# Reordering of weight preparation, prologue and last-tile work across the engines in a hand-synchronised expert and FFN kernel

A Trainium2 kernel in raw Bass, reviewed for correctness before it was run.

## The reference

~~~python
import numpy as np
import jax
import jax.numpy as jnp
def _softmax(x, axis=-1):
    return jax.nn.softmax(x, axis=axis)
def _gelu(x):
    return jax.nn.gelu(x, approximate=True)
def _silu(x):
    return jax.nn.silu(x)
def _sigmoid(x):
    return jax.nn.sigmoid(x)
def _layernorm(x, axis=-1, eps=1e-05):
    m = jnp.mean(x, axis=axis, keepdims=True)
    v = jnp.var(x, axis=axis, keepdims=True)
    return (x - m) / jnp.sqrt(v + eps)
def _scatter_add(tgt, idx, src, axis=0):
    return tgt.at[idx].add(src)
def _segment_sum(src, seg, n):
    return jax.ops.segment_sum(src, seg, n)
kernel_name = 'mk_xattn_ffn_d1_seqx_r4_04f980'
def setup_inputs(seed: int=0):
    np.random.seed(seed)
    _w = jnp.asarray
    def _rec_inputs():
        import jax
        import jax.numpy as jnp
        _rk = jax.random.key(seed)
        x = -0.000125 + 0.9999 * jax.random.normal(jax.random.fold_in(_rk, 1), (4, 512, 512), jnp.float32)
        _lenS = 512 - jax.random.randint(jax.random.fold_in(_rk, 7), (4,), 0, max(1, 512 // 4) + 1, jnp.int32)
        _lenS2 = 512 - jax.random.randint(jax.random.fold_in(_rk, 8), (4,), 0, max(1, 512 // 4) + 1, jnp.int32)
        itok_BxS_13_99985 = jax.random.randint(jax.random.fold_in(_rk, 11), (4, 512), 13, 99986, jnp.int32)
        _ctx_2048P = jax.random.normal(jax.random.fold_in(_rk, 12), (4, 16, 512), jnp.float32)
        _ctx_2048c = jax.random.dirichlet(jax.random.fold_in(_rk, 512), 0.3 * jnp.ones((16,), jnp.float32), (4, 512))
        _ctx_2048t = jnp.einsum('bsk,bkd->bsd', _ctx_2048c, _ctx_2048P)
        _ctx_2048t = _ctx_2048t * jax.lax.rsqrt(jnp.mean(jnp.square(_ctx_2048t)) + 1e-12) * 0.953939
        ctx_2048 = 6.82029e-06 + 0.0200006 * (_ctx_2048t + 0.3 * jax.random.normal(jax.random.fold_in(_rk, 612), (4, 512, 512), jnp.float32))
        return (x, itok_BxS_13_99985, ctx_2048)
    x, itok_BxS_13_99985, ctx_2048 = _rec_inputs()
    def _L0_xattn_setup():
        import jax, jax.numpy as jnp
        import numpy as np
        B, S, D = (4, 1024, 512)
        E = 4
        F = 2048 // E
        VOCAB = 25000
        key = jax.random.key(seed)
        k1, k2, k3, k4, k5 = jax.random.split(key, 5)
        hidden_states = jax.random.normal(k1, (B, S, D), dtype=jnp.float32)
        token_ids = jax.random.randint(k2, (B, S), 0, VOCAB, dtype=jnp.int64)
        Wg = jax.random.normal(k3, (E, F, D), dtype=jnp.float32) * 0.02
        Wu = jax.random.normal(k4, (E, F, D), dtype=jnp.float32) * 0.02
        Wd = jax.random.normal(k5, (E, D, F), dtype=jnp.float32) * 0.02
        return {'hidden_states': hidden_states, 'token_ids': token_ids, 'Wg': Wg, 'Wu': Wu, 'Wd': Wd}
    _L0_xattn_all = _L0_xattn_setup()
    _L0_xattn_in = {k: v for k, v in _L0_xattn_all.items() if k in ()}
    del _L0_xattn_all
    def _L0_ffn_setup():
        import jax, jax.numpy as jnp
        import numpy as np
        def binarize_weight(w):
            alpha = jnp.mean(jnp.abs(w), axis=tuple(range(1, w.ndim)), keepdims=True)
            bw = jnp.where(w >= 0, 1.0, -1.0) * alpha
            return jax.lax.stop_gradient(bw - w) + w
        key = jax.random.key(seed)
        k1, k2, k3 = jax.random.split(key, 3)
        in_features, out_features = (512, 512)
        x = jax.random.normal(k1, (8, 512, in_features), dtype=jnp.float32)
        std = np.sqrt(2.0 / out_features).astype(np.float32)
        weight = jax.random.normal(k2, (out_features, in_features), dtype=jnp.float32) * std
        bias = jax.random.normal(k3, (out_features,), dtype=jnp.float32) * 0.01
        return {'x': x, 'weight': weight, 'bias': bias}
    _L0_ffn_all = _L0_ffn_setup()
    _L0_ffn_in = {k: v for k, v in _L0_ffn_all.items() if k in ('weight', 'bias')}
    del _L0_ffn_all
    return {'x': x, 'itok_BxS_13_99985': itok_BxS_13_99985, 'ctx_2048': ctx_2048, 'L0_ffn_weight': _L0_ffn_in['weight'], 'L0_ffn_bias': _L0_ffn_in['bias']}
def reference(x, itok_BxS_13_99985, ctx_2048, L0_ffn_weight, L0_ffn_bias):
    import jax
    import jax.numpy as jnp
    def _L0_xattn_ref(hidden_states, token_ids, Wg, Wu, Wd):
        import jax, jax.numpy as jnp
        import numpy as np
        B, S, D = (4, 1024, 512)
        E = 4
        F = 2048 // E
        VOCAB = 25000
        tokens_per_expert = VOCAB // E
        tid = jnp.clip(token_ids, 0, VOCAB - 1)
        expert_ids = jnp.minimum(tid // tokens_per_expert, E - 1)
        out = jnp.zeros_like(hidden_states)
        for e in range(E):
            g = jax.nn.silu(jnp.einsum('bsd,fd->bsf', hidden_states, Wg[e]))
            u = jnp.einsum('bsd,fd->bsf', hidden_states, Wu[e])
            y = jnp.einsum('bsf,df->bsd', g * u, Wd[e])
            out = jnp.where((expert_ids == e)[..., None], y, out)
        return out
    def _L0_ffn_ref(x, weight, bias):
        import jax, jax.numpy as jnp
        import numpy as np
        def binarize_weight(w):
            alpha = jnp.mean(jnp.abs(w), axis=tuple(range(1, w.ndim)), keepdims=True)
            bw = jnp.where(w >= 0, 1.0, -1.0) * alpha
            return jax.lax.stop_gradient(bw - w) + w
        bw = binarize_weight(weight)
        return jnp.einsum('bsi,oi->bso', x, bw) + bias
    x = x + _L0_xattn_ref(_layernorm(x, axis=-1), itok_BxS_13_99985, ctx_2048, ctx_2048, ctx_2048)
    x = x + _L0_ffn_ref(_layernorm(x, axis=-1), L0_ffn_weight, L0_ffn_bias)
    return x
_drawn_inputs = setup_inputs
def setup_inputs(seed=0):
    import zlib
    import numpy as np
    out = dict(_drawn_inputs(seed))
    spreads = {}
    factors = {'L0_ffn_bias': 8.0}
    for name, (base, spread) in spreads.items():
        noise = np.random.default_rng([zlib.crc32(name.encode()), seed]).standard_normal(out[name].shape)
        drawn = base * np.exp(spread * noise) if base else spread * noise
        out[name] = jnp.asarray(drawn.astype(out[name].dtype))
    for name, factor in factors.items():
        out[name] = (out[name] * factor).astype(out[name].dtype)
    return out
~~~

## The kernel before

This version passed the check below.

~~~python
from contextlib import ExitStack
import concourse.bass as bass
from concourse import mybir
P = 128
D = 512
KD = D // P
E = 4
VOCAB = 25000
PER_EXPERT = VOCAB // E
T = 4 * 512
NC = T // P
NT = NC + E - 1
NTP = NT + 1
EPS = 1e-5
POOL_CHUNKS = 4
LOOP_FROM, LOOP_TO = 4, NT - 3
LAST = NT + 2
def xattn_ffn(nc, x, token_ids, ctx_w, weight, bias, out):
    f32, f32r, f16, i32 = mybir.dt.float32, mybir.dt.float32r, mybir.dt.float16, mybir.dt.int32
    ALU, ACT, AX = mybir.AluOpType, mybir.ActivationFunctionType, mybir.AxisListType
    ctx = ExitStack()
    with ctx:
        def sb(name, shape, dt=f32):
            return ctx.enter_context(nc.sbuf_tensor(name, shape, dt))
        def sem(name):
            return ctx.enter_context(nc.semaphore(name))
        def bank(name):
            return ctx.enter_context(nc.psum_tensor(name, [P, D], f32))
        ps_hT, ps_z, ps_gT, ps_y = bank("ps_hT"), bank("ps_z"), bank("ps_gT"), bank("ps_y")
        ps_h2T, ps_m = bank("ps_h2T"), bank("ps_m")
        ps_prep = [bank("ps_prep0"), bank("ps_prep1")]
        ps_rank, ps_chunk_sum, ps_total, ps_slot = ps_y[:, 0:E * NC], ps_m[:, 0:1], ps_h2T[:, 0:E], ps_hT[:, 0:NTP]
        nat = sb("nat", [P, E + 1, KD, D])
        ct_hi = sb("ct_hi", [P, E * KD * D], f32r)
        ct_lo = sb("ct_lo", [P, E * KD * D], f32r)
        half_sign = sb("half_sign", [P, KD, D], f32r)
        alpha2 = sb("alpha2", [P, D])
        bias_bc = sb("bias_bc", [P, D])
        ident = sb("ident", [P, P])
        ones = sb("ones", [P, P])
        before = sb("before", [P, P], f16)
        ones_col = sb("ones_col", [P, 2], f16)
        chunk_before = sb("chunk_before", [P, E, NC], f16)
        chunk_of = sb("chunk_of", [P, E], f16)
        iota_lane = sb("iota_lane", [P, P], f16)
        iota_tile = sb("iota_tile", [P, NTP])
        iota_128 = sb("iota_128", [P, NC])
        token_no = sb("token_no", [P, NC])
        dropped = sb("dropped", [P, 1])
        minus_half = sb("minus_half", [P, 1])
        tid = sb("tid", [P, NC], i32)
        reached = sb("reached", [P, E + 1, NC])
        onehot = sb("onehot", [P, 2 * E, NC], f16)
        chunk_sum = sb("chunk_sum", [P, P], f16)
        full = sb("full", [P, E, NC])
        tiles_of = sb("tiles_of", [P, E])
        tile_from = sb("tile_from", [P, E])
        rank = sb("rank", [P, E, NC])
        rank1 = sb("rank1", [P, E, NC])
        slot = sb("slot", [P, NC], i32)
        lane_i, tile_i = sb("lane_i", [P, NC], i32), sb("tile_i", [P, NC], i32)
        lane, tile = sb("lane", [P, NC]), sb("tile", [P, NC])
        lane_hot = sb("lane_hot", [P, NC, P], f16)
        tile_hot = sb("tile_hot", [P, NC, NTP])
        tile_val = sb("tile_val", [P, NC, NTP], f16)
        is_empty = sb("is_empty", [P, NTP])
        gather_idx = sb("gather_idx", [P, NTP], i32)
        scatter_idx = sb("scatter_idx", [P, NTP], i32)
        at_least_e = sb("at_least_e", [P, E - 1, NTP])
        expert_of = sb("expert_of", [P, NTP], i32)
        xs = sb("xs", [P, NT * D])
        bn1, bn2 = sb("bn1", [P, 6]), sb("bn2", [P, 6])
        mv1, mv2 = sb("mv1", [P, 2]), sb("mv2", [P, 2])
        var1, var2 = sb("var1", [P, 1]), sb("var2", [P, 1])
        rs1, rs2 = sb("rs1", [P, 1]), sb("rs2", [P, 1])
        nm1, nm2 = sb("nm1", [P, 1]), sb("nm2", [P, 1])
        h, h2 = sb("h", [P, D]), sb("h2", [P, D])
        hT_hi, hT_lo = sb("hT_hi", [P, D], f32r), sb("hT_lo", [P, D], f32r)
        silu, gu = sb("silu", [P, D]), sb("gu", [P, D])
        gT_hi, gT_lo = sb("gT_hi", [P, D], f32r), sb("gT_lo", [P, D], f32r)
        h2T_hi, h2T_lo = sb("h2T_hi", [P, D], f32r), sb("h2T_lo", [P, D], f32r)
        scaled = sb("scaled", [P, D])
        row_abs = sb("row_abs", [P, KD])
        abs_bc = sb("abs_bc", [P, KD, P])
        out_rows = [sb("out_rows0", [P, D]), sb("out_rows1", [P, D])]
        out_idx = [sb("out_idx0", [P, 1], i32), sb("out_idx1", [P, 1], i32)]
        s_stats1, s_const1, s_h = sem("s_stats1"), sem("s_const1"), sem("s_h")
        s_hT_ps, s_hT_hi, s_hT_lo = sem("s_hT_ps"), sem("s_hT_hi"), sem("s_hT_lo")
        s_z, s_silu, s_gu = sem("s_z"), sem("s_silu"), sem("s_gu")
        s_gT_ps, s_gT_hi, s_gT_lo = sem("s_gT_ps"), sem("s_gT_hi"), sem("s_gT_lo")
        s_y, s_x1, s_stats2, s_const2, s_h2 = sem("s_y"), sem("s_x1"), sem("s_stats2"), sem("s_const2"), sem("s_h2")
        s_h2T_ps, s_h2T_hi, s_h2T_lo = sem("s_h2T_ps"), sem("s_h2T_hi"), sem("s_h2T_lo")
        s_m, s_scaled, s_xb, s_out = sem("s_m"), sem("s_scaled"), sem("s_xb"), sem("s_out")
        s_bn1, s_bn2 = sem("s_bn1"), sem("s_bn2")
        s_var1, s_rs1 = sem("s_var1"), sem("s_rs1")
        s_var2, s_rs2 = sem("s_var2"), sem("s_rs2")
        s_out_idx = sem("s_out_idx")
        s_scattered = [sem("s_scattered0"), sem("s_scattered1")]
        EARLY = LOOP_FROM + 3
        s_x = [sem(f"s_rows{j}") for j in range(EARLY)]
        s_x_rest = sem("s_rows_rest")
        s_tid, s_bias = sem("s_tid"), sem("s_bias")
        s_nat = [sem(f"s_nat{w}") for w in range(E + 1)]
        s_ident, s_mask0, s_masks, s_iotas = sem("s_ident"), sem("s_mask0"), sem("s_masks"), sem("s_iotas")
        s_prep_ps, s_prep_hi, s_prep_lo = sem("s_prep_ps"), sem("s_prep_hi"), sem("s_prep_lo")
        s_row_abs, s_abs_bc, s_alpha_ps, s_alpha = sem("s_row_abs"), sem("s_abs_bc"), sem("s_alpha_ps"), sem("s_alpha")
        s_lane_hot = sem("s_lane_hot")
        s_table = sem("s_table")
        s_waited = sem("s_waited")
        s_route = sem("s_route")
        s_onehot_ps, s_rank_ps, s_slot_ps = sem("s_onehot_ps"), sem("s_rank_ps"), sem("s_slot_ps")
        s_gather_idx, s_scatter_idx, s_expert = sem("s_gather_idx"), sem("s_scatter_idx"), sem("s_expert")
        R = {name: n + 1 for n, name in enumerate((
            "zeroed", "reached0", "reached_end", "reached1", "reached2", "reached3", "onehot", "chunk_sum",
            "full", "tiles0", "tiles_of", "from0", "from1", "from2", "from3", "shifted", "masked", "slot",
            "lane_i", "tile_i", "lane", "tile", "lane_hot", "tile_hot", "tile_val", "empty", "at_least"))}
        WEIGHT = E
        PREPS = {0: WEIGHT, 1: 2, 2: 3}
        FIRST_HALF, SECOND_HALF = range(KD // 2), range(KD // 2, KD)
        prep_order = [(w, k) for w in (0, 1, *PREPS.values()) for k in range(KD)]
        prep_no = {wk: n for n, wk in enumerate(prep_order)}
        def prep_bank(n):
            return [ps_prep[0], ps_prep[1], ps_z, ps_gT][n] if n < KD else ps_prep[n % 2]
        def prep_bank_free(n):
            return 0 if n < KD else n - 3 if n < KD + 2 else n - 1
        def tile_of(buf, j):
            return buf[:, bass.ds(j * D, D)]
        def has(j):
            return not isinstance(j, int) or 0 <= j < NT
        def at_least(eng, s, n):
            if not isinstance(n, int) or n > 0:
                eng.wait_ge(s, n)
        def waited(eng):
            eng.sem_inc(s_waited, 1)
        def iterate(eng, body):
            for i in range(0, LOOP_FROM):
                body(i)
            with eng.Fori(LOOP_FROM, LOOP_TO) as i:
                body(i)
            for i in range(LOOP_TO, LAST + 1):
                body(i)
        block = ctx.enter_context(nc.Block())
        @block.sync
        def _(sp):
            sp.dma_start(tid[:], token_ids.rearrange("(p c) -> p c", p=P)).then_inc(s_tid, 16)
            for w in (0, 1, WEIGHT, 2, 3):
                if w == 2:
                    sp.wait_ge(s_x[2], 16)
                src = weight if w == WEIGHT else ctx_w[w]
                sp.dma_start(nat[:, w], src.rearrange("(b p) d -> p b d", p=P)).then_inc(s_nat[w], 16)
            sp.dma_start(bias_bc[:], bias.partition_broadcast(P)).then_inc(s_bias, 16)
        @block.gpsimd
        def _(pool):
            g = nc.gpsimd
            g.memset(ident[:], 0.0).then_inc(s_mask0, 1)
            g.memset(before[:], 1.0).then_inc(s_mask0, 1)
            g.memset(chunk_before[:], 1.0).then_inc(s_mask0, 1)
            g.memset(chunk_of[:], 1.0).then_inc(s_mask0, 1)
            g.memset(ones_col[:], 1.0).then_inc(s_masks, 1)
            g.memset(minus_half[:], -0.5).then_inc(s_masks, 1)
            pool.wait_ge(s_mask0, 4)
            g.affine_select(out=before[:], in_=before[:], compare_op=ALU.is_gt, fill=0.0, base=0,
                            pattern=[[1, P]], channel_multiplier=-1).then_inc(s_masks, 1)
            g.affine_select(out=chunk_before[:], in_=chunk_before[:], compare_op=ALU.is_gt, fill=0.0, base=0,
                            pattern=[[NC, E], [1, NC]], channel_multiplier=-1).then_inc(s_mask0, 1)
            g.affine_select(out=chunk_of[:], in_=chunk_of[:], compare_op=ALU.is_ge, fill=0.0, base=0,
                            pattern=[[-NC, E]], channel_multiplier=1).then_inc(s_mask0, 1)
            g.affine_select(out=ident[:], in_=ident[:], compare_op=ALU.not_equal, fill=1.0, base=0,
                            pattern=[[-1, P]], channel_multiplier=1).then_inc(s_ident, 1)
            pool.wait_ge(s_mask0, 6)
            g.affine_select(out=chunk_before[:], in_=chunk_before[:], compare_op=ALU.is_ge, fill=0.0, base=0,
                            pattern=[[-NC, E], [0, NC]], channel_multiplier=1).then_inc(s_masks, 1)
            g.affine_select(out=chunk_of[:], in_=chunk_of[:], compare_op=ALU.is_ge, fill=0.0, base=NC - 1,
                            pattern=[[NC, E]], channel_multiplier=-1).then_inc(s_masks, 1)
            g.iota(iota_128[:], pattern=[[P, NC]], base=0, channel_multiplier=0,
                   allow_small_or_imprecise_dtypes=True).then_inc(s_iotas, 1)
            g.iota(iota_lane[:], pattern=[[1, P]], base=0, channel_multiplier=0,
                   allow_small_or_imprecise_dtypes=True).then_inc(s_iotas, 1)
            g.iota(iota_tile[:], pattern=[[1, NTP]], base=0, channel_multiplier=0,
                   allow_small_or_imprecise_dtypes=True).then_inc(s_iotas, 1)
            g.iota(token_no[:], pattern=[[1, NC]], base=1, channel_multiplier=NC,
                   allow_small_or_imprecise_dtypes=True).then_inc(s_iotas, 1)
            g.iota(dropped[:], pattern=[[1, 1]], base=1 + T, channel_multiplier=1,
                   allow_small_or_imprecise_dtypes=True).then_inc(s_iotas, 1)
            def gather(j):
                pool.indirect_dma_start(
                    out=xs[:, j * D:(j + 1) * D], out_offset=None, in_=x,
                    in_offset=bass.IndirectOffsetOnAxis(ap=gather_idx[:, j:j + 1], axis=0),
                    bounds_check=T - 1, oob_is_err=False).then_inc(s_x[j] if j < EARLY else s_x_rest, 16)
            def constants(j, mv, var, rs, nm, s_stats, s_var, s_rs, s_done, s_used):
                at_least(pool, s_stats, j + 1)
                waited(pool)
                g.tensor_scalar(var[:], mv[:, 1:2], EPS, None, ALU.add).then_inc(s_var, 1)
                pool.wait_ge(s_var, j + 1)
                at_least(pool, s_used, j)
                g.tensor_tensor(rs[:], var[:], minus_half[:], ALU.pow).then_inc(s_rs, 1)
                pool.wait_ge(s_rs, j + 1)
                waited(pool)
                g.tensor_scalar(nm[:], mv[:, 0:1], rs[:], -1.0, ALU.mult, ALU.mult).then_inc(s_done, 1)
            def constants1(j):
                constants(j, mv1, var1, rs1, nm1, s_stats1, s_var1, s_rs1, s_const1, s_h)
            def finish(j, half):
                at_least(pool, s_scaled, j + 1)
                at_least(pool, s_xb, j + 1)
                if not isinstance(j, int) or j >= 2:
                    pool.wait_ge(s_scattered[half], (j - half) * 8)
                g.tensor_tensor(out_rows[half][:], tile_of(xs, j), scaled[:], ALU.add).then_inc(s_out, 1)
                g.tensor_copy(out_idx[half][:], scatter_idx[:, bass.ds(j, 1)]).then_inc(s_out_idx, 1)
                pool.wait_ge(s_out, j + 1)
                pool.wait_ge(s_out_idx, j + 1)
                waited(pool)
                pool.indirect_dma_start(
                    out=out, out_offset=bass.IndirectOffsetOnAxis(ap=out_idx[half][:], axis=0),
                    in_=out_rows[half][:], in_offset=None,
                    bounds_check=T - 1, oob_is_err=False).then_inc(s_scattered[half], 16)
            pool.wait_ge(s_route, R["tile"])
            for c in range(NC - POOL_CHUNKS, NC):
                last = g.tensor_scalar(lane_hot[:, c], iota_lane[:], lane[:, c:c + 1], None, ALU.is_equal)
            last.then_inc(s_lane_hot, 1)
            pool.wait_ge(s_gather_idx, 1)
            for j in range(3):
                gather(j)
            constants1(0)
            gather(3)
            constants1(1)
            gather(4)
            gather(5)
            pool.wait_ge(s_bias, 16)
            def body(i, half):
                if has(i + 2):
                    constants1(i + 2)
                if has(i - 3):
                    if isinstance(i, int) and i == 3:
                        pool.wait_ge(s_scatter_idx, 1)
                    finish(i - 3, 1 - half)
                if isinstance(i, int) and i < LOOP_FROM:
                    for j in range(6 + i * 4, min(NT, 10 + i * 4)):
                        gather(j)
                if has(i - 1):
                    constants(i - 1, mv2, var2, rs2, nm2, s_stats2, s_var2, s_rs2, s_const2, s_h2)
                    at_least(pool, s_h2, i)
                    g.tensor_tensor(tile_of(xs, i - 1), tile_of(xs, i - 1), bias_bc[:], ALU.add).then_inc(s_xb, 1)
            for i in range(0, LOOP_FROM):
                body(i, i % 2)
            with pool.Fori(LOOP_FROM, LOOP_TO, 2) as i:
                body(i, 0)
                body(i + 1, 1)
            for i in range(LOOP_TO, LAST + 1):
                body(i, i % 2)
            pool.wait_ge(s_scattered[0], 16 * ((NT + 1) // 2))
            pool.wait_ge(s_scattered[1], 16 * (NT // 2))
        @block.scalar
        def _(act):
            a = nc.scalar
            def prep_hi(w, blocks=range(KD)):
                if w == WEIGHT:
                    return
                for k in blocks:
                    n = prep_no[w, k]
                    act.wait_ge(s_prep_ps, n + 1)
                    at = (w * KD + k) * D
                    a.activation(ct_hi[:, at:at + D], prep_bank(n)[:], ACT.Copy).then_inc(s_prep_hi, 1)
            def norm1(j):
                at_least(act, s_const1, j + 1)
                at_least(act, s_hT_ps, j)
                a.activation(h[:], tile_of(xs, j), ACT.Identity, bias=nm1[:], scale=rs1[:]).then_inc(s_h, 1)
            def body(i):
                if has(i):
                    if isinstance(i, int) and i == 0:
                        act.wait_ge(s_table, 1)
                    at_least(act, s_z, i + 1)
                    a.activation(silu[:], ps_z[:], ACT.Silu).then_inc(s_silu, 1)
                if has(i - 2):
                    at_least(act, s_h2T_ps, i - 1)
                    at_least(act, s_m, i - 2)
                    a.activation(h2T_hi[:], ps_h2T[:], ACT.Copy).then_inc(s_h2T_hi, 1)
                if has(i + 1):
                    at_least(act, s_hT_ps, i + 2)
                    a.activation(hT_hi[:], ps_hT[:], ACT.Copy).then_inc(s_hT_hi, 1)
                if isinstance(i, int) and i in PREPS:
                    prep_hi(PREPS[i], FIRST_HALF)
                if has(i + 2):
                    norm1(i + 2)
                if isinstance(i, int) and i in PREPS:
                    prep_hi(PREPS[i], SECOND_HALF)
                if has(i):
                    at_least(act, s_gT_ps, i + 1)
                    a.activation(gT_hi[:], ps_gT[:], ACT.Copy).then_inc(s_gT_hi, 1)
                if has(i - 1):
                    at_least(act, s_const2, i)
                    at_least(act, s_h2T_ps, i - 1)
                    a.activation(h2[:], tile_of(xs, i - 1), ACT.Identity, bias=nm2[:], scale=rs2[:]).then_inc(s_h2, 1)
                if isinstance(i, int) and i < 2:
                    act.wait_ge(s_nat[WEIGHT], 16)
                    for b in (FIRST_HALF, SECOND_HALF)[i]:
                        a.activation(silu[:], nat[:, WEIGHT, b], ACT.Abs,
                                     accum_out=row_abs[:, b:b + 1]).then_inc(s_row_abs, 1)
                        act.wait_ge(s_row_abs, b + 1)
                if isinstance(i, int) and i == 2:
                    act.wait_ge(s_alpha_ps, 1)
                    a.activation(alpha2[:], ps_prep[0][:], ACT.Copy).then_inc(s_alpha, 1)
            act.wait_ge(s_route, R["reached0"])
            a.activation(silu[:, 0:1], ones[:, 0:1], ACT.Silu).then_inc(s_table, 1)
            prep_hi(0)
            prep_hi(1)
            norm1(0)
            act.wait_ge(s_hT_ps, 1)
            a.activation(hT_hi[:], ps_hT[:], ACT.Copy).then_inc(s_hT_hi, 1)
            norm1(1)
            iterate(act, body)
        @block.vector
        def _(dve):
            v = nc.vector
            v.memset(ones[:], 1.0).then_inc(s_route, 1)
            def step(name, ins):
                ins.then_inc(s_route, 1)
            def after(name):
                dve.wait_ge(s_route, R[name])
            step("reached0", v.memset(reached[:, 0], 1.0))
            step("reached_end", v.memset(reached[:, E], 0.0))
            dve.wait_ge(s_tid, 16)
            for e in range(1, E):
                step(f"reached{e}", v.tensor_scalar(reached[:, e], tid[:], float(PER_EXPERT * e), None, ALU.is_ge))
            v.memset(onehot[:, E:2 * E], 0.0).then_inc(s_masks, 1)
            after("reached3")
            step("onehot", v.tensor_tensor(onehot[:, 0:E], reached[:, 0:E], reached[:, 1:E + 1], ALU.subtract))
            dve.wait_ge(s_onehot_ps, 1)
            step("chunk_sum", v.tensor_scalar(chunk_sum[:], ones[:], ps_chunk_sum, None, ALU.mult))
            dve.wait_ge(s_iotas, 5)
            dve.wait_ge(s_rank_ps, 1)
            step("full", v.tensor_tensor(full[:], ps_total.unsqueeze(2).broadcast_to([P, E, NC]),
                                         iota_128[:].unsqueeze(1).broadcast_to([P, E, NC]), ALU.is_gt))
            after("full")
            step("tiles0", v.tensor_reduce(tiles_of[:], full[:], AX.X, ALU.add))
            after("tiles0")
            step("tiles_of", v.tensor_scalar(tiles_of[:], tiles_of[:], 1.0, None, ALU.max))
            step("from0", v.memset(tile_from[:, 0:1], 0.0))
            for e in range(1, E):
                after(f"from{e - 1}")
                step(f"from{e}", v.tensor_tensor(tile_from[:, e:e + 1], tile_from[:, e - 1:e],
                                                 tiles_of[:, e - 1:e], ALU.add))
            after("from3")
            step("shifted", v.scalar_tensor_tensor(
                out=rank1[:], in0=tile_from[:].unsqueeze(2).broadcast_to([P, E, NC]), scalar=float(P),
                in1=ps_rank.rearrange("p (e c) -> p e c", e=E), op0=ALU.mult, op1=ALU.add))
            after("shifted")
            step("masked", v.tensor_tensor(rank[:], rank1[:], onehot[:, 0:E], ALU.mult))
            after("masked")
            with nc.allow_low_precision(reason="whole numbers below 2^12"):
                step("slot", v.tensor_reduce(slot[:], rank[:].rearrange("p e c -> p c e"), AX.X, ALU.add))
            after("slot")
            step("lane_i", v.tensor_scalar(lane_i[:], slot[:], P - 1, None, ALU.bitwise_and))
            step("tile_i", v.tensor_scalar(tile_i[:], slot[:], P.bit_length() - 1, None, ALU.logical_shift_right))
            after("tile_i")
            step("lane", v.tensor_copy(lane[:], lane_i[:]))
            step("tile", v.tensor_copy(tile[:], tile_i[:]))
            after("tile")
            for c in range(NC - POOL_CHUNKS):
                last = v.tensor_scalar(lane_hot[:, c], iota_lane[:], lane[:, c:c + 1], None, ALU.is_equal)
            step("lane_hot", last)
            step("tile_hot", v.tensor_tensor(tile_hot[:], tile[:].unsqueeze(2).broadcast_to([P, NC, NTP]),
                                             iota_tile[:].unsqueeze(1).broadcast_to([P, NC, NTP]), ALU.is_equal))
            after("tile_hot")
            step("tile_val", v.tensor_tensor(tile_val[:], tile_hot[:],
                                             token_no[:].unsqueeze(2).broadcast_to([P, NC, NTP]), ALU.mult))
            dve.wait_ge(s_slot_ps, 1)
            v.tensor_scalar(gather_idx[:], ps_slot, 1.0, 0.0, ALU.subtract, ALU.max).then_inc(s_gather_idx, 1)
            step("empty", v.tensor_scalar(is_empty[:], ps_slot, 0.0, dropped[:], ALU.is_equal, ALU.mult))
            step("at_least", v.tensor_tensor(at_least_e[:], iota_tile[:].unsqueeze(1).broadcast_to([P, E - 1, NTP]),
                                             tile_from[:, 1:E].unsqueeze(2).broadcast_to([P, E - 1, NTP]), ALU.is_ge))
            after("at_least")
            v.scalar_tensor_tensor(out=scatter_idx[:], in0=ps_slot, scalar=-1.0, in1=is_empty[:],
                                   op0=ALU.add, op1=ALU.add).then_inc(s_scatter_idx, 1)
            with nc.allow_low_precision(reason="whole numbers below 4"):
                v.tensor_reduce(expert_of[:], at_least_e[:].rearrange("p e t -> p t e"), AX.X, ALU.add)\
                 .then_inc(s_expert, 1)
            def prep_lo(w, blocks=range(KD)):
                for k in blocks:
                    n = prep_no[w, k]
                    if w == WEIGHT:
                        dve.wait_ge(s_prep_ps, n + 1)
                        v.tensor_scalar(half_sign[:, k], prep_bank(n)[:], 0.0, -0.5, ALU.is_ge, ALU.add)\
                         .then_inc(s_prep_lo, 1)
                    else:
                        dve.wait_ge(s_prep_hi, sum(o[0] != WEIGHT for o in prep_order[:n + 1]))
                        at = (w * KD + k) * D
                        v.tensor_tensor(ct_lo[:, at:at + D], prep_bank(n)[:], ct_hi[:, at:at + D].bitcast(f32),
                                        ALU.subtract).then_inc(s_prep_lo, 1)
            def stats1(j):
                if isinstance(j, int) and j < EARLY:
                    dve.wait_ge(s_x[j], 16)
                at_least(dve, s_stats1, j)
                waited(dve)
                v.bn_stats(bn1[:], tile_of(xs, j)).then_inc(s_bn1, 1)
                dve.wait_ge(s_bn1, j + 1)
                at_least(dve, s_const1, j)
                waited(dve)
                v.bn_aggr(mv1[:], bn1[:]).then_inc(s_stats1, 1)
            def rest(lo, ps, hi, s_hi, s_lo, j):
                at_least(dve, s_hi, j + 1)
                v.tensor_tensor(lo[:], ps[:], hi[:].bitcast(f32), ALU.subtract).then_inc(s_lo, 1)
            def body(i):
                if has(i - 3):
                    if isinstance(i, int) and i == 3:
                        dve.wait_ge(s_alpha, 1)
                    at_least(dve, s_m, i - 2)
                    at_least(dve, s_out, i - 3)
                    v.tensor_tensor(scaled[:], ps_m[:], alpha2[:], ALU.mult).then_inc(s_scaled, 1)
                if isinstance(i, int) and i == 2:
                    for b in range(KD):
                        dve.wait_ge(s_row_abs, b + 1)
                        v.tensor_scalar(abs_bc[:, b], ones[:], row_abs[:, b:b + 1], 2.0 / D, ALU.mult, ALU.mult)\
                         .then_inc(s_abs_bc, 1)
                if has(i):
                    at_least(dve, s_silu, i + 1)
                    at_least(dve, s_gT_ps, i)
                    v.tensor_tensor(gu[:], ps_z[:], silu[:], ALU.mult).then_inc(s_gu, 1)
                if has(i - 2):
                    rest(h2T_lo, ps_h2T, h2T_hi, s_h2T_hi, s_h2T_lo, i - 2)
                if has(i + 1):
                    rest(hT_lo, ps_hT, hT_hi, s_hT_hi, s_hT_lo, i + 1)
                if isinstance(i, int) and i in PREPS:
                    prep_lo(PREPS[i], FIRST_HALF)
                if has(i + 3):
                    stats1(i + 3)
                if has(i - 1):
                    at_least(dve, s_y, i)
                    v.tensor_tensor(tile_of(xs, i - 1), ps_y[:], tile_of(xs, i - 1), ALU.add).then_inc(s_x1, 1)
                    dve.wait_ge(s_x1, i)
                    at_least(dve, s_stats2, i - 1)
                    waited(dve)
                    v.bn_stats(bn2[:], tile_of(xs, i - 1)).then_inc(s_bn2, 1)
                    dve.wait_ge(s_bn2, i)
                    at_least(dve, s_const2, i - 1)
                    waited(dve)
                    v.bn_aggr(mv2[:], bn2[:]).then_inc(s_stats2, 1)
                if isinstance(i, int) and i in PREPS:
                    prep_lo(PREPS[i], SECOND_HALF)
                if has(i):
                    rest(gT_lo, ps_gT, gT_hi, s_gT_hi, s_gT_lo, i)
                if isinstance(i, int) and i == LOOP_FROM - 1:
                    dve.wait_ge(s_x_rest, 16 * (NT - EARLY))
            prep_lo(0)
            stats1(0)
            prep_lo(1)
            rest(hT_lo, ps_hT, hT_hi, s_hT_hi, s_hT_lo, 0)
            stats1(1)
            stats1(2)
            iterate(dve, body)
        @block.tensor
        def _(pe):
            t = nc.tensor
            pe.wait_ge(s_masks, 6)
            pe.wait_ge(s_route, R["onehot"])
            flat = onehot[:].rearrange("p e c -> p (e c)")
            t.matmul(ps_chunk_sum, flat, ones_col[:, 0:1], start=True, stop=True).then_inc(s_onehot_ps, 1)
            t.matmul(ps_rank, before[:], flat[:, 0:E * NC], start=True, stop=False)
            pe.wait_ge(s_route, R["chunk_sum"])
            t.matmul(ps_rank, chunk_sum[:], chunk_before[:].rearrange("p e c -> p (e c)"), start=False, stop=True)
            t.matmul(ps_total, chunk_sum[:], chunk_of[:], start=True, stop=True).then_inc(s_rank_ps, 1)
            def transpose(ps, src):
                for b in range(KD):
                    last = t.transpose(ps[:, b * P:(b + 1) * P], src(b), ident[:])
                return last
            def prep(w, blocks=range(KD)):
                pe.wait_ge(s_nat[w], 16)
                for k in blocks:
                    n = prep_no[w, k]
                    at_least(pe, s_prep_lo, prep_bank_free(n))
                    transpose(prep_bank(n), lambda b: nat[:, w, b, k * P:(k + 1) * P]).then_inc(s_prep_ps, 1)
            def transpose1(j):
                at_least(pe, s_h, j + 1)
                at_least(pe, s_hT_lo, j)
                transpose(ps_hT, lambda b: h[:, b * P:(b + 1) * P]).then_inc(s_hT_ps, 1)
            def product(ps, hi, lo, expert):
                for k in range(KD):
                    blk = slice(k * P, (k + 1) * P)
                    c_hi = ct_hi[:, bass.ds(expert * (KD * D) + k * D, D)]
                    c_lo = ct_lo[:, bass.ds(expert * (KD * D) + k * D, D)]
                    t.matmul(ps[:], hi[:, blk], c_hi, start=(k == 0), stop=False)
                    t.matmul(ps[:], hi[:, blk], c_lo, start=False, stop=False)
                    last = t.matmul(ps[:], lo[:, blk], c_hi, start=False, stop=(k == KD - 1))
                return last
            def expert(j):
                return pe.value_load(expert_of[0:1, bass.ds(j, 1)], min_val=0, max_val=E - 1)
            def body(i):
                if has(i):
                    at_least(pe, s_hT_lo, i + 1)
                    at_least(pe, s_gu, i)
                    if isinstance(i, int) and i < E:
                        pe.wait_ge(s_prep_lo, prep_no[i, KD - 1] + 1)
                    product(ps_z, hT_hi, hT_lo, expert(i)).then_inc(s_z, 1)
                if has(i - 2):
                    at_least(pe, s_h2, i - 1)
                    at_least(pe, s_h2T_lo, i - 2)
                    transpose(ps_h2T, lambda b: h2[:, b * P:(b + 1) * P]).then_inc(s_h2T_ps, 1)
                if has(i + 1):
                    transpose1(i + 1)
                if isinstance(i, int) and i in PREPS:
                    prep(PREPS[i], FIRST_HALF)
                if has(i - 1):
                    at_least(pe, s_gT_lo, i)
                    at_least(pe, s_x1, i - 1)
                    product(ps_y, gT_hi, gT_lo, expert(i - 1)).then_inc(s_y, 1)
                if isinstance(i, int) and i in PREPS:
                    prep(PREPS[i], SECOND_HALF)
                if has(i):
                    at_least(pe, s_gu, i + 1)
                    at_least(pe, s_gT_lo, i)
                    transpose(ps_gT, lambda b: gu[:, b * P:(b + 1) * P]).then_inc(s_gT_ps, 1)
                if isinstance(i, int) and i == 2:
                    pe.wait_ge(s_abs_bc, KD)
                    pe.wait_ge(s_prep_lo, len(prep_order))
                    for b in range(KD):
                        last = t.matmul(ps_prep[0][:, b * P:(b + 1) * P], abs_bc[:, b], ident[:], start=True, stop=True)
                    last.then_inc(s_alpha_ps, 1)
                if has(i - 2):
                    at_least(pe, s_h2T_lo, i - 1)
                    at_least(pe, s_scaled, i - 2)
                    for k in range(KD):
                        blk = slice(k * P, (k + 1) * P)
                        t.matmul(ps_m[:], h2T_hi[:, blk], half_sign[:, k], start=(k == 0), stop=False)
                        last = t.matmul(ps_m[:], h2T_lo[:, blk], half_sign[:, k], start=False, stop=(k == KD - 1))
                    last.then_inc(s_m, 1)
            pe.wait_ge(s_ident, 1)
            prep(0)
            pe.wait_ge(s_route, R["tile_val"])
            pe.wait_ge(s_lane_hot, 1)
            for c in range(NC):
                last = t.matmul(ps_slot, lane_hot[:, c], tile_val[:, c], start=(c == 0), stop=(c == NC - 1))
            last.then_inc(s_slot_ps, 1)
            prep(1)
            transpose1(0)
            pe.wait_ge(s_expert, 1)
            iterate(pe, body)
def kernel(x, itok_BxS_13_99985, ctx_2048, L0_ffn_weight, L0_ffn_bias):
    import numpy as np
    import concourse.bacc as bacc
    from concourse.bass_utils import run_bass_kernel_spmd
    given = {"x": np.ascontiguousarray(x).reshape(T, D), "token_ids": np.ascontiguousarray(itok_BxS_13_99985).reshape(T),
             "ctx_w": np.ascontiguousarray(ctx_2048), "weight": np.ascontiguousarray(L0_ffn_weight),
             "bias": np.ascontiguousarray(L0_ffn_bias)}
    nc = bacc.Bacc("TRN2", target_bir_lowering=False, num_devices=1)
    args = [nc.dram_tensor(f"in_{n}", a.shape, mybir.dt.from_np(a.dtype), kind="ExternalInput").ap()
            for n, a in given.items()]
    out = nc.dram_tensor("out_rows_dram", (T, D), mybir.dt.float32, kind="ExternalOutput").ap()
    xattn_ffn(nc, *args, out)
    r = run_bass_kernel_spmd(nc, [{f"in_{n}": a for n, a in given.items()}], core_ids=[0])
    return r.results[0]["out_rows_dram"].reshape(4, 512, D)
~~~

## The change

The change brings the third and fourth expert weights forward and prepares the FFN sign weight last, since it is needed only when the first FFN product starts. The second expert's preparation is split around the first tile's transpose, so that tile 0 enters the pipeline earlier. Expert numbers are loaded at the head of each TensorE trip. At trip `NT` the last tile's second product, residual and statistics run ahead of older work to shorten the tail, and one lane-hot chunk moves from GpSimd to VectorE.

~~~diff
--- before.py
+++ after.py
@@ -11,9 +11,9 @@
 NC = T // P
 NT = NC + E - 1
 NTP = NT + 1
 EPS = 1e-5
-POOL_CHUNKS = 4
+POOL_CHUNKS = 3
 LOOP_FROM, LOOP_TO = 4, NT - 3
 LAST = NT + 2
 def xattn_ffn(nc, x, token_ids, ctx_w, weight, bias, out):
     f32, f32r, f16, i32 = mybir.dt.float32, mybir.dt.float32r, mybir.dt.float16, mybir.dt.int32
@@ -114,9 +114,9 @@
             "zeroed", "reached0", "reached_end", "reached1", "reached2", "reached3", "onehot", "chunk_sum",
             "full", "tiles0", "tiles_of", "from0", "from1", "from2", "from3", "shifted", "masked", "slot",
             "lane_i", "tile_i", "lane", "tile", "lane_hot", "tile_hot", "tile_val", "empty", "at_least"))}
         WEIGHT = E
-        PREPS = {0: WEIGHT, 1: 2, 2: 3}
+        PREPS = {0: 2, 1: 3, 2: WEIGHT}
         FIRST_HALF, SECOND_HALF = range(KD // 2), range(KD // 2, KD)
         prep_order = [(w, k) for w in (0, 1, *PREPS.values()) for k in range(KD)]
         prep_no = {wk: n for n, wk in enumerate(prep_order)}
         def prep_bank(n):
@@ -142,10 +142,10 @@
         block = ctx.enter_context(nc.Block())
         @block.sync
         def _(sp):
             sp.dma_start(tid[:], token_ids.rearrange("(p c) -> p c", p=P)).then_inc(s_tid, 16)
-            for w in (0, 1, WEIGHT, 2, 3):
-                if w == 2:
+            for w in (0, 1, 2, 3, WEIGHT):
+                if w == 3:
                     sp.wait_ge(s_x[2], 16)
                 src = weight if w == WEIGHT else ctx_w[w]
                 sp.dma_start(nat[:, w], src.rearrange("(b p) d -> p b d", p=P)).then_inc(s_nat[w], 16)
             sp.dma_start(bias_bc[:], bias.partition_broadcast(P)).then_inc(s_bias, 16)
@@ -301,12 +301,13 @@
                     a.activation(alpha2[:], ps_prep[0][:], ACT.Copy).then_inc(s_alpha, 1)
             act.wait_ge(s_route, R["reached0"])
             a.activation(silu[:, 0:1], ones[:, 0:1], ACT.Silu).then_inc(s_table, 1)
             prep_hi(0)
-            prep_hi(1)
+            prep_hi(1, FIRST_HALF)
             norm1(0)
             act.wait_ge(s_hT_ps, 1)
             a.activation(hT_hi[:], ps_hT[:], ACT.Copy).then_inc(s_hT_hi, 1)
+            prep_hi(1, SECOND_HALF)
             norm1(1)
             iterate(act, body)
         @block.vector
         def _(dve):
@@ -398,9 +399,22 @@
                 v.bn_aggr(mv1[:], bn1[:]).then_inc(s_stats1, 1)
             def rest(lo, ps, hi, s_hi, s_lo, j):
                 at_least(dve, s_hi, j + 1)
                 v.tensor_tensor(lo[:], ps[:], hi[:].bitcast(f32), ALU.subtract).then_inc(s_lo, 1)
+            def residual(j):
+                at_least(dve, s_y, j + 1)
+                v.tensor_tensor(tile_of(xs, j), ps_y[:], tile_of(xs, j), ALU.add).then_inc(s_x1, 1)
+            def stats2(j):
+                dve.wait_ge(s_x1, j + 1)
+                at_least(dve, s_stats2, j)
+                waited(dve)
+                v.bn_stats(bn2[:], tile_of(xs, j)).then_inc(s_bn2, 1)
+                dve.wait_ge(s_bn2, j + 1)
+                at_least(dve, s_const2, j)
+                waited(dve)
+                v.bn_aggr(mv2[:], bn2[:]).then_inc(s_stats2, 1)
             def body(i):
+                last_tile_first = isinstance(i, int) and i == NT
                 if has(i - 3):
                     if isinstance(i, int) and i == 3:
                         dve.wait_ge(s_alpha, 1)
                     at_least(dve, s_m, i - 2)
@@ -414,37 +428,34 @@
                 if has(i):
                     at_least(dve, s_silu, i + 1)
                     at_least(dve, s_gT_ps, i)
                     v.tensor_tensor(gu[:], ps_z[:], silu[:], ALU.mult).then_inc(s_gu, 1)
+                if last_tile_first:
+                    residual(i - 1)
+                    stats2(i - 1)
                 if has(i - 2):
                     rest(h2T_lo, ps_h2T, h2T_hi, s_h2T_hi, s_h2T_lo, i - 2)
                 if has(i + 1):
                     rest(hT_lo, ps_hT, hT_hi, s_hT_hi, s_hT_lo, i + 1)
                 if isinstance(i, int) and i in PREPS:
                     prep_lo(PREPS[i], FIRST_HALF)
                 if has(i + 3):
                     stats1(i + 3)
-                if has(i - 1):
-                    at_least(dve, s_y, i)
-                    v.tensor_tensor(tile_of(xs, i - 1), ps_y[:], tile_of(xs, i - 1), ALU.add).then_inc(s_x1, 1)
-                    dve.wait_ge(s_x1, i)
-                    at_least(dve, s_stats2, i - 1)
-                    waited(dve)
-                    v.bn_stats(bn2[:], tile_of(xs, i - 1)).then_inc(s_bn2, 1)
-                    dve.wait_ge(s_bn2, i)
-                    at_least(dve, s_const2, i - 1)
-                    waited(dve)
-                    v.bn_aggr(mv2[:], bn2[:]).then_inc(s_stats2, 1)
+                if has(i - 1) and not last_tile_first:
+                    residual(i - 1)
                 if isinstance(i, int) and i in PREPS:
                     prep_lo(PREPS[i], SECOND_HALF)
+                if has(i - 1) and not last_tile_first:
+                    stats2(i - 1)
                 if has(i):
                     rest(gT_lo, ps_gT, gT_hi, s_gT_hi, s_gT_lo, i)
                 if isinstance(i, int) and i == LOOP_FROM - 1:
                     dve.wait_ge(s_x_rest, 16 * (NT - EARLY))
             prep_lo(0)
             stats1(0)
-            prep_lo(1)
+            prep_lo(1, FIRST_HALF)
             rest(hT_lo, ps_hT, hT_hi, s_hT_hi, s_hT_lo, 0)
+            prep_lo(1, SECOND_HALF)
             stats1(1)
             stats1(2)
             iterate(dve, body)
         @block.tensor
@@ -482,40 +493,51 @@
                     last = t.matmul(ps[:], lo[:, blk], c_hi, start=False, stop=(k == KD - 1))
                 return last
             def expert(j):
                 return pe.value_load(expert_of[0:1, bass.ds(j, 1)], min_val=0, max_val=E - 1)
+            def transpose2(j):
+                at_least(pe, s_h2, j + 1)
+                at_least(pe, s_h2T_lo, j)
+                transpose(ps_h2T, lambda b: h2[:, b * P:(b + 1) * P]).then_inc(s_h2T_ps, 1)
+            def product2(j, e):
+                at_least(pe, s_gT_lo, j + 1)
+                at_least(pe, s_x1, j)
+                product(ps_y, gT_hi, gT_lo, e).then_inc(s_y, 1)
             def body(i):
+                e_now = expert(i) if has(i) else None
+                e_prev = expert(i - 1) if has(i - 1) else None
+                last_tile_first = isinstance(i, int) and i == NT
                 if has(i):
                     at_least(pe, s_hT_lo, i + 1)
                     at_least(pe, s_gu, i)
                     if isinstance(i, int) and i < E:
                         pe.wait_ge(s_prep_lo, prep_no[i, KD - 1] + 1)
-                    product(ps_z, hT_hi, hT_lo, expert(i)).then_inc(s_z, 1)
+                    product(ps_z, hT_hi, hT_lo, e_now).then_inc(s_z, 1)
+                if last_tile_first:
+                    product2(i - 1, e_prev)
                 if has(i - 2):
-                    at_least(pe, s_h2, i - 1)
-                    at_least(pe, s_h2T_lo, i - 2)
-                    transpose(ps_h2T, lambda b: h2[:, b * P:(b + 1) * P]).then_inc(s_h2T_ps, 1)
+                    transpose2(i - 2)
                 if has(i + 1):
                     transpose1(i + 1)
                 if isinstance(i, int) and i in PREPS:
                     prep(PREPS[i], FIRST_HALF)
-                if has(i - 1):
-                    at_least(pe, s_gT_lo, i)
-                    at_least(pe, s_x1, i - 1)
-                    product(ps_y, gT_hi, gT_lo, expert(i - 1)).then_inc(s_y, 1)
+                if has(i - 1) and not last_tile_first:
+                    product2(i - 1, e_prev)
                 if isinstance(i, int) and i in PREPS:
                     prep(PREPS[i], SECOND_HALF)
                 if has(i):
                     at_least(pe, s_gu, i + 1)
                     at_least(pe, s_gT_lo, i)
                     transpose(ps_gT, lambda b: gu[:, b * P:(b + 1) * P]).then_inc(s_gT_ps, 1)
                 if isinstance(i, int) and i == 2:
                     pe.wait_ge(s_abs_bc, KD)
-                    pe.wait_ge(s_prep_lo, len(prep_order))
+                    pe.wait_ge(s_prep_lo, len(prep_order) - 1)
                     for b in range(KD):
                         last = t.matmul(ps_prep[0][:, b * P:(b + 1) * P], abs_bc[:, b], ident[:], start=True, stop=True)
                     last.then_inc(s_alpha_ps, 1)
                 if has(i - 2):
+                    if isinstance(i, int) and i == 2:
+                        pe.wait_ge(s_prep_lo, len(prep_order))
                     at_least(pe, s_h2T_lo, i - 1)
                     at_least(pe, s_scaled, i - 2)
                     for k in range(KD):
                         blk = slice(k * P, (k + 1) * P)
@@ -528,10 +550,11 @@
             pe.wait_ge(s_lane_hot, 1)
             for c in range(NC):
                 last = t.matmul(ps_slot, lane_hot[:, c], tile_val[:, c], start=(c == 0), stop=(c == NC - 1))
             last.then_inc(s_slot_ps, 1)
-            prep(1)
+            prep(1, FIRST_HALF)
             transpose1(0)
+            prep(1, SECOND_HALF)
             pe.wait_ge(s_expert, 1)
             iterate(pe, body)
 def kernel(x, itok_BxS_13_99985, ctx_2048, L0_ffn_weight, L0_ffn_bias):
     import numpy as np
~~~

## The check

The check is the build for the chip, then a run in the instruction-level simulator with its race detector on. The run must end, and the outputs must be finite and agree with the reference within bounds. The ways it can end:

A. it passes
B. a data race: two accesses to the same memory (SBUF, PSUM or DRAM) that nothing orders, a PSUM bank conflict among them
C. a semaphore race: a wait that different increments can meet, or an increment or clear that is not ordered with a wait and can change what the wait sees
D. deadlock or hang: instructions wait on each other for ever, whether the build finds the cycle, the simulator stops, or the run times out
E. NaN or inf turns up in an output or on the way
F. wrong values: finite, but they differ from the reference by more than the check allows
G. a read of memory that was never written or still holds another tile's data, or an access out of bounds
H. the build refuses the kernel: no space, an operand or instruction that the hardware rules do not allow, or a check of the builder such as low-precision accumulation
I. the chip stops the program with an error

## The review, before the run

Numbers used: `NT` = 19, `LOOP_FROM` = 4, `LOOP_TO` = 16, `LAST` = 21. Preparation steps `n` are now 0-3 (expert 0), 4-7 (1), 8-11 (2), 12-15 (3) and 16-19 (`WEIGHT`).

**Preparation banks.** For n = 4 and 5, `prep_bank_free` gives 1 and 2, the subtractions of n = 0 and 1. From n = 6 it gives n-1, which covers n-2, the previous user of that `ps_prep` bank. VectorE still calls `prep_lo` in ascending n. Its `s_prep_hi` threshold is n+1 for all n ≤ 15, matching ScalarE's increments, and `WEIGHT` steps wait on `s_prep_ps`. ScalarE's read of a bank is covered because `prep_lo` follows `prep_hi`.

**Relaxed alpha wait.** This is the most suspicious edit. `len(prep_order) - 1` is 19, so n = 18, the last user of `ps_prep[0]`, has been read. Only n = 19 may still be in flight, and it is in `ps_prep[1]`. The first `ps_m` product reads all of `half_sign`, but a new wait for 20 stands before it at i = 2. Later products follow on the same engine.

**Expert readiness.** Each expert has at least one tile, so tile i has expert ≤ i. The waits `prep_no[i, KD - 1] + 1` are 4, 8, 12 and 16 for i = 0..3, and the new order reaches each in time. `product2(i-1)` uses an expert already covered.

**Prologue cycle check.**
- ScalarE does hi 4 and 5, then `norm1(0)`.
- VectorE does `stats1(0)`, lo 4 and 5, then `hT_lo`.
- TensorE does n = 4 and 5, `transpose1(0)`, then n = 6 and 7, which need lo ≥ 5 and 6. Both come before the `hT_lo` wait on VectorE.
- `ps_slot` shares `ps_hT`. `transpose1(0)` waits for `s_h`, which descends from `stats1(0)`, issued after every VectorE read of `ps_slot`.

**Trips 1 and 2.** `stats2` now follows the second half of `prep_lo`.
- At i = 1 that half needs ScalarE's hi 14 and 15, which need TensorE after `product2(0)`, `s_gT_lo` ≥ 1 and lo ≥ 13 and 14. None of these needs `stats2(0)`.
- ScalarE's `h2(0)`, which does need `stats2(0)`, comes after its hi work.
- At i = 2 the first `WEIGHT` half gives lo 17 and 18, which free n = 18 and 19.
- `s_row_abs` reaches 4 at the end of ScalarE's trip 1, without needing VectorE's trip 2.

**Scratch `silu`.** The Abs passes follow `gT_hi(i)`. That depends on `s_gT_ps`, hence on `s_gu`, so VectorE has finished reading `silu`.

**DMA order.** SP waits for `s_x[2]` before expert 3. Gather 2 needs only the routing and `prep(0)`, so no loop forms. The bias load follows the same wait as before, and GpSimd waits for bias only after gathers 0-5.

**Trip 19.** TensorE's `product2(18)` needs `s_gT_lo` ≥ 19 and `s_x1` ≥ 18, both from VectorE's trip 18.
- VectorE's `residual(18)` needs `s_y` ≥ 19, now first on TensorE. `stats2(18)` needs `s_stats2` ≥ 18, from VectorE's own trip 18, and `s_const2` ≥ 18, from GpSimd's trip 18.
- `transpose2(17)` needs `s_h2` ≥ 18 from ScalarE's trip 18. `h2T_lo(17)` then follows without a cycle.
- Each piece runs once, because the ordinary branch has `not last_tile_first`.
- `bn2`, `mv2` and `ps_y` keep their reuse waits.

**Loop body.** For a symbolic i, `last_tile_first` is false and no preparation runs, so the instruction order is unchanged except for the two `value_load` calls. `(i-1)+1` equals the earlier threshold.

**Lane-hot split.** VectorE covers chunks 0-12 and GpSimd 13-15; TensorE waits for both.

**Numerics and space.** The arithmetic and its accumulation order per tile are unchanged. No buffer is added, and the eight PSUM banks are the same.

The place that deserves least trust is `e_now` and `e_prev` held together at the head of TensorE's `body`. This lengthens register lifetimes and relies on each `value_load` having its own register. `s_expert` is waited before the first load, and indices stay in 0..18 through `has`.

Chances: A 90%, B 3%, C 1%, D 2%, E 0.5%, F 1.5%, G 0.5%, H 1%, I 0.5%.

Forecast: A

## The result

The version passed the check.

## Which parts matter

Each of these was run through the same check:

- the change without its part at lines 492 to 504 (from `product(ps_z, hT_hi, hT_lo, expert(i)).then_inc(s_z, 1)`) of the kernel before: passed the check

## Why

The version passed. Six places are checked below, and in each the order can be traced to waits or to queue order in the code. The slips named below were not run.

**`half_sign` is now made last.** `PREPS = {0: 2, 1: 3, 2: WEIGHT}` gives the sign weight steps n = 16 to 19, made at trip 2. TensorE's first `ps_m` product also belongs to trip 2. In the old order the old alpha wait for 20 covered `half_sign`, which was then steps 8 to 11.

The alpha wait is now `len(prep_order) - 1`, which is 19, so step 19 may still be in flight. The product's own `s_h2T_lo` wait does not help, because on VectorE the `h2T_lo` step stands before `prep_lo(PREPS[i], FIRST_HALF)`. The new `pe.wait_ge(s_prep_lo, len(prep_order))` under `i == 2` closes this. Without it TensorE could read `half_sign[:, 3]` with nothing ordering that read after VectorE's write. Later trips follow the wait on the same engine.

**The weaker alpha wait.** Alpha overwrites `ps_prep[0]`. Step 18 is the last user of that bank and step 19 uses `ps_prep[1]`. A count of 19 says that VectorE has finished reading step 18. A wait of 18 would let the alpha matmuls overwrite the bank during that read.

**The split second expert.** TensorE's order is `prep(1, FIRST_HALF)`, `transpose1(0)`, `prep(1, SECOND_HALF)`. ScalarE's order is the first half, `norm1(0)`, the `hT_hi` copy, the second half.

Had ScalarE kept `prep_hi(1)` whole, its step n = 6 would stand before `norm1(0)` and wait for `s_prep_ps` of 7. TensorE makes that increment only after `transpose1(0)`, which waits for `s_h` from `norm1(0)`. Each engine would then hold what the other needs behind its own wait. In the version as written, steps 6 and 7 need `s_prep_lo` of 5 and 6, and VectorE produces both before its `hT_lo` wait.

**Trip 19.** VectorE puts `residual(18)` and `stats2(18)` ahead of the `h2T_lo` work for tile 17. The residual waits for `s_y` of 19. TensorE's `product2(18)` needs `s_gT_lo` of 19 and `s_x1` of 18, both from VectorE's trip 18.

The run without TensorE's part at lines 492 to 504 decides one point. There TensorE keeps its old order, with the tile 17 transpose before the tile 18 product, while VectorE uses the new one, and the check still passed. The transpose waits only on work of trip 18, so VectorE's early wait closes no cycle. TensorE's reorder is therefore not needed for correctness.

The guards `not last_tile_first` do matter in the full version. A second `product2(18)` would wait for `s_gT_lo` of 19 and `s_x1` of 18, both already met, and could overwrite `ps_y` while `residual(18)` reads it.

**Expert readiness.** `tiles_of` is raised to at least 1, so tile j has an expert no greater than j. The waits of 4, 8, 12 and 16 in trips 0 to 3 match the order 0, 1, 2, 3.

**Moving `stats2` behind the second preparation half.** At trip 1, ScalarE's `norm1(3)` stands between its two halves and needs `s_const1` of 4. GpSimd issues `constants1(i + 2)` before the `constants(i - 1, ...)` that waits for `stats2`, so no loop forms.

The evidence does not settle whether the change saves time. It also does not test the other parts separately: only the TensorE part at lines 492 to 504 was left out.

## On a chip

The pass shows neither that the reordering is faster on a chip nor how the engines' real timing falls; no timing is shown. The Trainium skill ("PSUM — Partial Sum Buffer") says two engines in one bank and quadrant at once raise an error, so the weaker alpha wait rests on steps 18 and 19 using different banks, which the code's `n % 2` gives.

## The review in hindsight

The forecast was right. The deciding step was the alpha paragraph: "n = 18, the last user of `ps_prep[0]`, has been read", followed by finding the new wait for 20 before the first `ps_m` product. That treats the bank and `half_sign` as two separate needs.

The prologue check was also done in queue order, which is what shows that the split is consistent.

There is one gap. For trip 1 the review says "None of these needs `stats2(0)`" but does not name `norm1(3)`, which stands between ScalarE's two halves and depends on GpSimd's `constants1(3)`. Its answer holds because GpSimd places `constants1` first in its body.

It named the hoisted `e_now` and `e_prev` as least trusted. The full version passed with them, and the version without the change's part at lines 492 to 504, which holds their uses, passed too.

## What to carry to other kernels

When a producer moves later, list every reader that an old, broader wait covered by accident, and see that each still comes behind a wait that covers it, its own or an earlier one on the same engine; here a count of 19 serves the bank and a count of 20 serves `half_sign`. When work is interleaved differently, write each engine's queue side by side and check what stands behind each wait. A reorder on one engine does not in every case have to be mirrored on its partner: the run with TensorE's old order passed, because the trip 19 waits ahead of its tile 18 product reached only into the trip before.
